# A change to a kernel

A Trainium2 kernel in Tile. Each change is traced through the code before it is run; then its result is given, and at the end why.

## The inputs

From the reference program:

~~~python
kernel_name = 'mk_conv_preact_d4_conv_nchw384_098fb3'
~~~

The reference program's inputs, by name, type and shape:

~~~text
x: float32 [8, 384, 32, 32]
L0_conv_in_proj_w: float32 [1536, 384]
L0_conv_conv_w: float32 [768, 3]
L0_conv_conv_b: float32 [768]
L0_conv_x_proj_w: float32 [56, 768]
L0_conv_dt_proj_w: float32 [768, 24]
L0_conv_dt_proj_b: float32 [768]
L0_conv_A_log: float32 [768, 16]
L0_conv_D: float32 [768]
L0_conv_out_proj_w: float32 [384, 768]
L1_conv_fft_filter: float32 [384, 8, 5]
L1_conv_w_in: float32 [384, 384]
L1_conv_w_dw: float32 [384, 1, 3, 3]
L1_conv_w_out: float32 [384, 192]
L2_conv_ln_w: float32 [384]
L2_conv_ln_b: float32 [384]
L2_conv_in_proj_w: float32 [1536, 384]
L2_conv_conv_w: float32 [768, 3]
L2_conv_conv_b: float32 [768]
L2_conv_x_proj_w: float32 [56, 768]
L2_conv_dt_proj_w: float32 [768, 24]
L2_conv_dt_proj_b: float32 [768]
L2_conv_A_log: float32 [768, 16]
L2_conv_D: float32 [768]
L2_conv_out_proj_w: float32 [384, 768]
L2_conv_mlp_w1: float32 [1536, 384]
L2_conv_mlp_b1: float32 [1536]
L2_conv_mlp_w2: float32 [384, 1536]
L2_conv_mlp_b2: float32 [384]
L3_conv_k: float32 [384, 1, 3, 3]
~~~

## The kernel

This version passes the check below.

~~~python
from collections import deque
from contextlib import ExitStack
import numpy as np
import concourse.bass as bass
import concourse.tile as tile
from concourse import mybir
from concourse._compat import with_exitstack
F32 = mybir.dt.float32
AF = mybir.ActivationFunctionType
ALU = mybir.AluOpType
PSUM = bass.MemoryType.PSUM
DRAM = bass.MemoryType.DRAM
P = 128
B, C, H, W = 8, 384, 32, 32
L = H * W
KC = C // P
DI = 2 * C
ND = DI // P
NS = 16
R = C // 16
DT0 = 2 * NS
RX = DT0 + 1 + R
T = 512
NCH = L // T
FF = 4 * C
NF = FF // P
Q96 = C // 4
PS = 8
GS = C // 32
GN_EPS = 1e-5
LN_EPS = 1e-5
E8 = 8
NSUB = 4
NQ = ND * NSUB
QUADS = [(k, s) for k in range(ND) for s in range(NSUB)]
NH = ND // 2
NEAR = [(k, m) for k in range(KC) for m in range(KC) if abs(k - m) <= 1]
AHEAD = 3
NDT = 7
NBANK = 3
SHARE = {"l0_": ((2, 2, 2, 2), (2, 2, 2, 2)), "l2_": ((2, 2, 2, 2), (2, 2, 2, 2))}
SET_EXP = "natural_log_exp_and_others"
def _flat(ap):
    return ap.rearrange("p a b -> p (a b)")
def _img(ap):
    return ap.rearrange("p (h w) -> p h w", w=W)
WAIT = "wait"
NEXT = "next"
EARLY = "early"
ROOM = {"l0_": (5.2, 3.0), "turn": (6.4, 3.0), "l2_": (6.4, 3.0)}
class Meter:
    def __init__(self, engine, work, key):
        self._engine, self._work, self._key = engine, work, key
    def __getattr__(self, name):
        call = getattr(self._engine, name)
        def counted(out_, *args, **kw):
            columns = 1
            for n in out_.shape[1:]:
                columns *= n
            self._work[self._key] += 0.1 + columns / 830
            return call(out_, *args, **kw)
        return counted
class Jobs:
    def __init__(self, work):
        self.work, self.jobs, self.needs = work, [], {}
        self.room = [0.0, 0.0]
    def add(self, kind, gen, first, last):
        self.jobs.append({"kind": kind, "gen": gen, "first": first, "last": last, "had": [], "got": None})
    def need(self, job):
        past, n = self.needs.get(job["kind"], ()), len(job["had"])
        return past[n] if n < len(past) else (1.0, 0.3)
    def piece(self, job):
        before = list(self.work)
        got = next(job["gen"], self)
        if got is WAIT:
            return False
        took = tuple(x - y for x, y in zip(self.work, before))
        job["had"].append(took)
        self.room = [x - y for x, y in zip(self.room, took)]
        job["got"] = got
        if got is self:
            self.needs[job["kind"]] = job["had"]
            self.jobs.remove(job)
        return True
    def in_order(self):
        return sorted(self.jobs, key=lambda job: job["last"])
    def begin(self, room):
        self.room = [max(min(x, y / 8), -y) + y for x, y in zip(self.room, room)]
        early = [job for job in self.in_order() if job["got"] is EARLY]
        for job in self.jobs:
            if job["got"] is NEXT:
                job["got"] = None
        if early:
            self.piece(early[0])
    def step(self, t, most=None):
        most = most and self.work[0] + most
        went = True
        while went and not (most and self.work[0] >= most):
            went = False
            for job in self.in_order():
                need = self.need(job)
                if job["got"] is None and job["first"] <= t and all(
                    y == 0 or x >= y - 0.1 for x, y in zip(self.room, need)
                ):
                    went = self.piece(job)
                    if went:
                        break
    def until(self, done):
        while not done():
            if not any(self.piece(job) for job in self.in_order()):
                raise RuntimeError("no job goes on")
@with_exitstack
def tile_conv_preact_d4(ctx: ExitStack, tc: tile.TileContext, a: dict, out: bass.AP):
    nc = tc.nc
    ctx.enter_context(tc.manual_schedule())
    const = ctx.enter_context(tc.tile_pool(name="const", bufs=1))
    dram = ctx.enter_context(tc.tile_pool(name="dram", bufs=1, space=DRAM))
    wk = ctx.enter_context(tc.tile_pool(name="wk", bufs=1))
    psg = ctx.enter_context(tc.tile_pool(name="psg", bufs=NBANK, space=PSUM))
    psa = ctx.enter_context(tc.tile_pool(name="psa", bufs=1, space=PSUM))
    psy = ctx.enter_context(tc.tile_pool(name="psy", bufs=1, space=PSUM))
    live = {"ps": 0, "dt": 0, "x": 0, "spm": False}
    work = [0.0, 0.0]
    jobs = Jobs(work)
    vector = Meter(nc.vector, work, 1)
    def mm(out_, lhsT, rhs, start=True, stop=True):
        columns = 1
        for n in rhs.shape[1:]:
            columns *= n
        work[0] += columns / 600
        nc.tensor.matmul(out_, lhsT, rhs, start=start, stop=stop)
    def ps_tile(name):
        while live["ps"] >= NBANK:
            yield WAIT
        live["ps"] += 1
        return psg.tile([P, 512], F32, tag="ps", name=name)
    def ps_done():
        live["ps"] -= 1
    def pipe(units, deep=2):
        flying = []
        units = deque(units)
        while units or flying:
            went = bool(flying)
            for f in list(flying):
                if f["stages"]:
                    f["stages"].popleft()(f["ps"])
                settle(f)
                if not f["stages"]:
                    flying.remove(f)
            if units and live["ps"] < NBANK and len(flying) < deep:
                went = True
                name, stages = units.popleft()
                live["ps"] += 1
                ps = psg.tile([P, 512], F32, tag="ps", name=name)
                stages[0](ps)
                f = {"stages": deque(stages[1:]), "ps": ps, "bank": True}
                settle(f)
                if f["stages"]:
                    flying.append(f)
            if units or flying:
                yield None if went else WAIT
    def settle(f):
        if f["bank"] and (not f["stages"] or f["stages"][0] is None):
            f["bank"] = False
            ps_done()
            if f["stages"]:
                f["stages"].popleft()
    def both(*stages):
        def run(ps):
            for stage in stages:
                stage(ps)
        return run
    act_set = {"now": None}
    def act(out_, in_, func, **kw):
        if func in (AF.Exp, AF.Ln):
            if act_set["now"] != "exp":
                nc.scalar.preload_act_table_set(SET_EXP)
                act_set["now"] = "exp"
        elif func not in (AF.Identity, AF.Copy, AF.Square, AF.Abs):
            act_set["now"] = func
        nc.scalar.activation(out_, in_, func, **kw)
    def exp_again():
        nc.scalar.preload_act_table_set(SET_EXP)
        act_set["now"] = "exp"
    def rsqrt(out_, in_, eps):
        act(out_, in_, AF.Ln, bias=eps)
        act(out_, out_, AF.Exp, scale=-0.5)
    gmat = const.tile([P, len(NEAR), P], F32, name="gmat")
    nc.sync.dma_start(gmat, a["c_group"].rearrange("q p c -> p q c"))
    sely = const.tile([P, NSUB, 32], F32, name="sely")
    nc.sync.dma_start(sely, a["c_sely"])
    selr = const.tile([P, NSUB, P], F32, name="selr")
    nc.sync.dma_start(selr, a["c_selr"])
    one_row = const.tile([RX, 1], F32, name="one_row")
    nc.sync.dma_start(one_row, a["c_one"])
    eps_gn = const.tile([P, 1], F32, name="eps_gn")
    nc.vector.memset(eps_gn, GN_EPS)
    eps_ln = const.tile([P, 1], F32, name="eps_ln")
    nc.vector.memset(eps_ln, LN_EPS)
    eye = const.tile([P, P], F32, name="eye")
    nc.sync.dma_start(eye, a["c_eye"])
    carry = const.tile([P, 4 * NQ], F32, name="carry")
    vec2 = const.tile([P, 48], F32, name="vec2")
    nc.sync.dma_start(vec2, a["l23_vec"])
    ln_w, ln_b, b1, b2 = (
        vec2[:, 0:3], vec2[:, 3:6], vec2[:, 6 : 6 + NF], vec2[:, 18:21],
    )
    dw3 = vec2[:, 21:48].rearrange("p (k t) -> p k t", t=9)
    ln_mean = const.tile([P, P], F32, name="ln_mean")
    nc.vector.memset(ln_mean, 1.0 / C)
    dAs = [psa.tile([P, T], F32, name=f"dA{j}") for j in range(4)]
    x_mid = dram.tile([B, C, L], F32, name="x_mid")
    def group_stats(block, all_read=lambda: None, between=None):
        st = wk.tile([P, KC, 2, 6], F32, tag="st", name="st", bufs=2)
        mv = wk.tile([P, KC, 2], F32, tag="mv", name="mv", bufs=2)
        for h in range(2):
            for k in range(KC):
                v, then = block(h, k)
                vector.bn_stats(st[:, k, h, :], v)
                then()
                if h == 1 and k == KC - 1:
                    all_read()
                yield between
        for k in range(KC):
            vector.bn_aggr(mv[:, k, :], _flat(st[:, k]))
        yield NEXT
        def group_mean(v):
            ps = yield from ps_tile("ps_gn")
            for m in range(KC):
                ks = [k for k, m_ in NEAR if m_ == m]
                for k in ks:
                    mm(
                        ps[:, m : m + 1],
                        gmat[:, NEAR.index((k, m)), :],
                        v[:, k, :],
                        start=k == ks[0],
                        stop=k == ks[-1],
                    )
            return ps[:, 0:KC].unsqueeze(2)
        ps = yield from group_mean(mv[:, :, 0:1])
        nmean = wk.tile([P, KC, 1], F32, tag="gnm", name="gnm", bufs=2)
        act(nmean, ps, AF.Copy, scale=-1.0)
        ps_done()
        dv = wk.tile([P, KC, 1], F32, tag="gdv", name="gdv", bufs=2)
        nc.gpsimd.tensor_add(dv, mv[:, :, 0:1], nmean)
        nc.gpsimd.tensor_mul(dv, dv, dv)
        nc.gpsimd.tensor_add(dv, dv, mv[:, :, 1:2])
        yield NEXT
        ps = yield from group_mean(dv)
        rstd = wk.tile([P, KC, 1], F32, tag="grstd", name="grstd", bufs=3)
        rsqrt(rstd, ps, eps_gn)
        ps_done()
        nbias = wk.tile([P, KC, 1], F32, tag="gnb", name="gnb", bufs=3)
        nc.gpsimd.tensor_mul(nbias, nmean, rstd)
        yield NEXT
        return rstd, nbias
    def group_norm(dst, src, k, stats):
        rstd, nbias = stats
        act(dst, src, AF.Identity, scale=rstd[:, k, :], bias=nbias[:, k, :])
    def load_rows(tile_, src, k=KC):
        nc.sync.dma_start(tile_, src.rearrange("(k p) l -> p k l", k=k))
    def load_mamba(pre):
        w = {}
        w["vec"] = wk.tile([P, ND, 4], F32, tag="w_vec", name="w_vec", bufs=2)
        nc.sync.dma_start(w["vec"], a[pre + "vec"])
        w["A"] = wk.tile([P, 4 * NQ], F32, tag="w_A", name="w_A", bufs=2)
        nc.sync.dma_start(w["A"], a[pre + "A"])
        w["in"] = wk.tile([P, KC, 2 * DI], F32, tag="w_in", name="w_in")
        for k in range(KC):
            nc.sync.dma_start(w["in"][:, k, :], a[pre + "in_proj"][k * P : (k + 1) * P, :])
        w["x"] = wk.tile([P, ND, RX], F32, tag="w_x", name="w_x")
        load_rows(w["x"], a[pre + "x_proj"], ND)
        w["dt"] = wk.tile([RX, DI], F32, tag="w_dt", name="w_dt")
        nc.sync.dma_start(w["dt"][DT0:RX, :], a[pre + "dt_proj"])
        nc.sync.dma_start(w["dt"][0:DT0, 0 : 2 * P], a["c_selbc"])
        act(w["A"], w["A"], AF.Exp)
        vector.tensor_scalar_mul(w["A"], w["A"], -1.0)
        return w
    def load_diagonal(w, pre):
        w["D"] = wk.tile([P, ND, P], F32, tag="w_D", name="w_D")
        nc.sync.dma_start(w["D"], a[pre + "D"].rearrange("d p q -> p d q"))
    def load_out(w, pre):
        w["out"] = wk.tile([P, ND, C], F32, tag="w_out", name="w_out")
        load_rows(w["out"], a[pre + "out_proj"], ND)
    def depthwise(pool, rows, todo):
        taps = [(n, t) for n in range(len(todo)) for t in range(9)]
        def diagonal(q):
            if q < len(taps):
                n, t = taps[q]
                d = pool.tile([P, rows], F32, tag="diag", name="diag", bufs=4)
                act(d[:rows], eye[:rows, :rows], AF.Copy, scale=todo[n][0][:, t : t + 1])
                return d[:rows]
        ready = deque(diagonal(q) for q in range(3))
        yield NEXT
        for q, (n, t) in enumerate(taps):
            if t == 0:
                ps = yield from ps_tile("ps_dw")
            _, window, take = todo[n]
            ready.append(diagonal(q + 3))
            mm(
                _img(ps[:rows]), ready.popleft(), window(t // 3, t % 3), start=t == 0,
                stop=t == 8,
            )
            if t == 8:
                take(ps[:rows])
                ps_done()
            if t % 3 == 2:
                yield
    def load_half(s):
        x = wk.tile([P, KC, T], F32, tag="xf", name="xf")
        load_rows(x, s["src"][s["b"], :, s["c"] * T : (s["c"] + 1) * T])
        return x
    def measure(s):
        blocks = [(h, k) for h in range(2) for k in range(KC)]
        loaded = {}
        def load(q):
            if q < len(blocks):
                h, k = blocks[q]
                x = loaded[h, k] = wk.tile([P, T], F32, tag="spm", name="xk", bufs=2)
                nc.sync.dma_start(
                    x, s["src"][s["b"], k * P : (k + 1) * P, h * T : (h + 1) * T]
                )
        live["spm"] = True
        load(0)
        load(1)
        yield NEXT
        def block(h, k):
            return loaded.pop((h, k)), lambda: load(blocks.index((h, k)) + 2)
        def all_read():
            live["spm"] = False
        s["stats"] = yield from group_stats(block, all_read, NEXT)
    def project(s, d, at):
        def run(ps):
            for k in range(KC):
                mm(
                    ps,
                    s["w"]["in"][:, k, at + d * P : at + (d + 1) * P],
                    s["xn"][:, k, :],
                    start=k == 0,
                    stop=k == KC - 1,
                )
        return run
    def gates(s, h):
        while "normed" not in s or (
            h == 0 and s["n"] > 0 and "half" not in chunks[s["n"] - 1]
        ):
            yield WAIT
        z = s["z", h] = wk.tile([P, NH, T], F32, tag="z", name="z", bufs=2)
        def evict(d):
            return lambda ps: act(z[:, d, :], ps, AF.Copy)
        yield from pipe(
            ("ps_z", [both(project(s, h * NH + d, DI), evict(d))]) for d in range(NH)
        )
        yield EARLY
        act(_flat(z), _flat(z), AF.Silu)
        exp_again()
        s["gates", h] = True
        yield
    def layer_norm(xn):
        ps = yield from ps_tile("ps_ln")
        for k in range(KC):
            mm(ps, ln_mean, xn[:, k, :], start=k == 0, stop=k == KC - 1)
        for k in range(KC):
            vector.tensor_sub(xn[:, k, :], xn[:, k, :], ps)
        ps_done()
        yield NEXT
        while live["spm"]:
            yield WAIT
        ps = yield from ps_tile("ps_lv")
        for k in range(KC):
            sq = wk.tile([P, T], F32, tag="spm", name="sq", bufs=2)
            act(sq, xn[:, k, :], AF.Square)
            mm(ps, ln_mean, sq, start=k == 0, stop=k == KC - 1)
        rsqrt(ps, ps, eps_ln)
        yield
        for k in range(KC):
            vector.scalar_tensor_tensor(
                xn[:, k, :], xn[:, k, :], ln_w[:, k : k + 1], ps, ALU.mult, ALU.mult
            )
        ps_done()
        yield NEXT
        for k in range(KC):
            act(xn[:, k, :], xn[:, k, :], AF.Identity, bias=ln_b[:, k : k + 1])
        yield NEXT
    def front(s):
        c, n = s["c"], s["n"]
        while n > 0 and ("gates", 1) not in chunks[n - 1]:
            yield WAIT
        xn = s["xn"] = load_half(s)
        if n % (B * NCH) == 0:
            layer_w[s["pre"]] = load_mamba(s["pre"])
        w = s["w"] = layer_w[s["pre"]]
        vec = w["vec"]
        yield NEXT
        for k in range(KC):
            group_norm(xn[:, k, :], xn[:, k, :], k, chunks[n - c]["stats"])
        yield NEXT
        if s["pre"] == "l2_":
            yield from layer_norm(xn)
        s["normed"] = True
        while n > 1 and "free" not in chunks[n - 2]:
            yield WAIT
        uh = s["u"] = [wk.tile([P, NH, T], F32, tag="u", name="u", bufs=4) for _ in range(2)]
        u = [uh[d // NH][:, d % NH, :] for d in range(ND)]
        if c < NCH - 1:
            s["xt"] = wk.tile([P, ND, 2], F32, tag="xt", name="xt")
        def tap(d):
            def run(ps):
                act(u[d], ps, AF.Identity, scale=vec[:, d, 2:3], bias=vec[:, d, 3:4])
                if c < NCH - 1:
                    act(s["xt"][:, d, :], ps[:, T - 2 : T], AF.Copy)
            return run
        def taps(d):
            def run(ps):
                for j in (1, 2):
                    vector.scalar_tensor_tensor(
                        u[d][:, j:T], ps[:, 0 : T - j], vec[:, d, 2 - j : 3 - j],
                        u[d][:, j:T], ALU.mult, ALU.add,
                    )
            return run
        yield from pipe(
            ("ps_in", [both(project(s, d, 0), tap(d), taps(d))]) for d in range(ND)
        )
        if c > 0:
            prev = chunks[n - 1]["xt"]
            hal = wk.tile([P, ND, 3], F32, tag="hal", name="hal")
            nc.gpsimd.tensor_mul(
                hal[:, :, 0:2], prev, vec[:, :, 0:1].to_broadcast([P, ND, 2])
            )
            nc.gpsimd.tensor_mul(hal[:, :, 2:3], prev[:, :, 1:2], vec[:, :, 1:2])
            nc.gpsimd.tensor_add(hal[:, :, 0:1], hal[:, :, 0:1], hal[:, :, 2:3])
            for h in range(2):
                nc.gpsimd.tensor_add(
                    uh[h][:, :, 0:2], uh[h][:, :, 0:2], hal[:, h * NH : (h + 1) * NH, 0:2]
                )
        yield EARLY
        for h in range(2):
            act(_flat(uh[h]), _flat(uh[h]), AF.Silu)
        exp_again()
        yield NEXT
        ps = yield from ps_tile("ps_x")
        for d in range(ND):
            mm(ps[:RX, :], w["x"][:, d, :], u[d], start=d == 0, stop=d == ND - 1)
        dbc = wk.tile([RX, T], F32, tag="dbc", name="dbc")
        act(dbc, ps[:RX, :], AF.Identity, bias=one_row)
        ps_done()
        yield NEXT
        bc = s["bc"] = wk.tile([P, 2, T], F32, tag="bc", name="bc", bufs=2)
        s["dt"], s["dud"] = {}, {}
        def spread(j):
            return both(
                lambda ps: mm(ps, w["dt"][0:DT0, j * P : (j + 1) * P], dbc[0:DT0, :]),
                lambda ps: act(bc[:, j, :], ps, AF.Copy),
            )
        def step_dt(d):
            got = {}
            def log(ps):
                mm(ps, w["dt"][DT0:RX, d * P : (d + 1) * P], dbc[DT0:RX, :])
                v = got["m"] = wk.tile([P, T], F32, tag="spm", name="spm", bufs=2)
                act(v, ps, AF.Abs)
                act(v, v, AF.Exp, scale=-1.0)
                act(v, v, AF.Ln, bias=1.0)
            def plus(ps):
                v = s["dt"][d] = wk.tile([P, T], F32, tag="dt", name="dt", bufs=NDT)
                vector.scalar_tensor_tensor(v, ps, 0.0, got["m"], ALU.max, ALU.add)
            def times_u(ps):
                v = got["du"] = wk.tile([P, T], F32, tag="du", name="du", bufs=2)
                nc.gpsimd.tensor_mul(v, s["dt"][d], u[d])
            def spill(ps):
                to = s["dud"][d] = dram.tile(
                    [NSUB * E8, 4, T], F32, tag="dud", name="dud", bufs=2 * ND
                )
                for j in range(4):
                    nc.sync.dma_start(to[:, j, :], got["du"][32 * j : 32 * (j + 1), :])
            return [both(log, plus), None, both(times_u, spill)]
        yield from pipe([("ps_bc", [spread(j)]) for j in range(2)])
        yield
        flying = []
        for d in range(ND):
            while live["dt"] >= NDT or live["spm"]:
                yield WAIT
            live["dt"] += 1
            flying.append(pipe([("ps_dt", step_dt(d))]))
            flying = [f for f in flying if next(f, f) is not f]
            yield NEXT
        while flying:
            flying = [f for f in flying if next(f, f) is not f]
            yield NEXT
    def begin(s, i):
        k, sub = QUADS[i]
        t = s["g", i] = wk.tile([P, 4, T], F32, tag="g", name="g", bufs=AHEAD + 1)
        nc.sync.dma_start(
            _flat(t),
            s["dud"][k][E8 * sub : E8 * (sub + 1)].rearrange("e j t -> e (j t)")
            .unsqueeze(0).to_broadcast([NS, E8, 4 * T]),
        )
    def times(s, i):
        for j in (0, 2):
            g = s["g", i][:, j : j + 2, :]
            nc.gpsimd.tensor_mul(
                g, g, s["bc"][:, 0, :].unsqueeze(1).to_broadcast([P, 2, T])
            )
    def decay(s, i):
        k, sub = QUADS[i]
        for j in range(4):
            rows = slice(32 * j, 32 * (j + 1))
            mm(dAs[j], selr[rows, sub, :], s["dt"][k][rows, :])
        if sub == NSUB - 1:
            live["dt"] -= 1
        for j in range(4):
            act(dAs[j], dAs[j], AF.Exp, scale=s["w"]["A"][:, 4 * i + j : 4 * i + j + 1])
    def scan(s, i):
        g = s["g", i]
        own = SHARE[s["pre"]][s["c"]][i % NSUB]
        for j in range(4):
            q = 4 * i + j
            nc.vector.tensor_tensor_scan(
                dAs[j] if j < own else g[:, j, :],
                dAs[j],
                g[:, j, :],
                0.0 if s["c"] == 0 else carry[:, q : q + 1],
                ALU.mult,
                ALU.add,
            )
            if j < own:
                if s["c"] < NCH - 1:
                    nc.vector.tensor_copy(carry[:, q : q + 1], dAs[j][:, T - 1 : T])
                nc.vector.tensor_mul(g[:, j, :], dAs[j], s["bc"][:, 1, :])
        if s["c"] < NCH - 1:
            nc.vector.tensor_copy(
                carry[:, 4 * i + own : 4 * i + 4].unsqueeze(2), g[:, own:4, T - 1 : T]
            )
        g = g[:, own:4, :]
        nc.gpsimd.tensor_mul(
            g, g, s["bc"][:, 1, :].unsqueeze(1).to_broadcast([P, 4 - own, T])
        )
    def gather(s, i):
        k, sub = QUADS[i]
        if sub == 0:
            s["y", k] = psy.tile([P, T], F32, tag="y", name="y")
        y = s["y", k]
        g = s.pop(("g", i))
        for j in range(4):
            mm(y[32 * j : 32 * (j + 1), :], sely[:, sub, :], g[:, j, :], sub == 0, False)
        if sub == NSUB - 1:
            u = s["u"][k // NH][:, k % NH, :]
            mm(y, s["w"]["D"][:, k, :], u, start=False)
            nc.vector.tensor_mul(u, y, s["z", k // NH][:, k % NH, :])
            if k == NH - 1:
                s["half"] = True
    def out_proj(s):
        while live["x"] == 3 or s["n"] > 0 and "ended" not in chunks[s["n"] - 1]:
            yield WAIT
        live["x"] += 1
        x = s["x"] = wk.tile([P, KC, T], F32, tag="x", name="x", bufs=3)
        load_rows(x, s["src"][s["b"], :, s["c"] * T : (s["c"] + 1) * T])
        last = s["pre"] == "l2_"
        if last:
            while "done" not in chunks[B * NCH - 1]:
                yield WAIT
            if p2 is None:
                open_p2()
            s["weights"] = weights()
            s["t"] = [p2.tile([P, T], F32, tag="t", name="t", bufs=3) for _ in range(KC)]
        def part(m, h):
            def run(ps):
                for d in range(h * NH, (h + 1) * NH):
                    mm(
                        ps, s["w"]["out"][:, d, m * P : (m + 1) * P],
                        s["u"][h][:, d % NH, :], start=d == 0, stop=d == ND - 1,
                    )
            return run
        def stages(m):
            if last:
                return [part(m, 0), both(part(m, 1), lambda ps: act(s["t"][m], ps, AF.Copy))]
            return [
                part(m, 0),
                both(part(m, 1), lambda ps: vector.tensor_add(x[:, m, :], ps, x[:, m, :])),
            ]
        yield from pipe(("ps_out", stages(m)) for m in range(KC))
        s["free"] = True
    def finish(s):
        yield from out_proj(s)
        t = NQ * s["n"]
        if s["n"] == B * NCH - 1:
            load_out(layer_w["l2_"], "l2_")
        if s["pre"] == "l2_":
            yield from mlp(s)
        s["ended"] = True
        if s["pre"] == "l2_":
            if s["c"] == NCH - 1:
                jobs.add("layer3", layer3(s), 0, t + 3 * NQ - 1)
        elif s["c"] == NCH - 1:
            until = 2 * NQ + 3 if s["n"] == B * NCH - 1 else 3 * NQ - 2
            jobs.add("layer1", layer1(s), 0, t + until)
    p2 = None
    ph = ExitStack()
    p1 = ph.enter_context(tc.tile_pool(name="p1", bufs=1))
    w1in = p1.tile([P, KC, C], F32, name="w1in")
    w1out = p1.tile([Q96, 2, C], F32, name="w1out")
    w1dw = p1.tile([Q96, 4, 9], F32, name="w1dw")
    dft = p1.tile([P, P], F32, name="dft")
    idft = p1.tile([P, P], F32, name="idft")
    gain = p1.tile([P, C], F32, name="gain")
    tp = p1.tile([Q96, 4, H + 2, W + 2], F32, name="tp")
    def load_layer1():
        load_rows(w1in, a["l1_w_in"])
        load_rows(w1out, a["l1_w_out"], 2)
        load_rows(w1dw, a["l1_w_dw"], 4)
        nc.sync.dma_start(dft, a["c_dft"])
        nc.sync.dma_start(idft, a["c_idft"])
        filt = p1.tile([40, C], F32, tag="tpix", name="filt", bufs=2)
        spread = p1.tile([40, P], F32, tag="tpix", name="spread", bufs=2)
        nc.sync.dma_start(filt, a["l1_filter"])
        nc.sync.dma_start(spread, a["c_spread"])
        yield
        ps = yield from ps_tile("ps_gain")
        mm(ps[:, :C], spread, filt)
        yield
        vector.tensor_copy(gain, ps[:, :C])
        ps_done()
        nc.gpsimd.memset(tp.rearrange("p k h w -> p (k h w)"), 0.0)
        yield
    def patch_pair(xl, hb, pp):
        got = {}
        def pixels(ps):
            for k in range(KC):
                mm(ps[:, :C], xl[:, k, pp, :], w1in[:, k, :], start=k == 0, stop=k == KC - 1)
            got["t"] = p1.tile([P, C], F32, tag="tpix", name="tpix", bufs=2)
            act(got["t"], ps[:, :C], AF.Copy)
        def frequencies(ps):
            mm(ps[:, :C], dft, got["t"])
        def filtered(ps):
            vector.tensor_mul(got["t"], ps[:, :C], gain)
        def back(ps):
            for j in range(4):
                mm(
                    ps[:Q96, j * P : (j + 1) * P], got["t"][:, j * Q96 : (j + 1) * Q96], idft
                )
            for j in range(4):
                act(
                    tp[:, j, 1 + PS * hb : 1 + PS * (hb + 1),
                       1 + 2 * PS * pp : 1 + 2 * PS * (pp + 1)],
                    ps[:Q96, j * P : (j + 1) * P].rearrange("p (h w) -> p h w", w=2 * PS),
                    AF.Copy,
                )
        return pixels, both(frequencies, filtered), back
    def layer1(s):
        b = s["b"]
        x = [chunks[s["n"] - 1]["x"], s["x"]]
        gn = yield from group_stats(lambda h, k: (x[h][:, k, :], lambda: None))
        for hb in range(H // PS):
            xl = p1.tile([P, KC, 2, P], F32, tag="xl", name="xl")
            for k in range(KC):
                group_norm(
                    xl[:, k].rearrange("p g (h w) -> p h g w", w=2 * PS),
                    x[hb // 2][:, k, hb % 2 * 256 : (hb % 2 + 1) * 256].rearrange(
                        "p (h g w) -> p h g w", g=2, w=2 * PS
                    ),
                    k,
                    gn,
                )
            yield NEXT
            for stages in zip(*(patch_pair(xl, hb, pp) for pp in range(2))):
                yield from pipe(("ps_t", [stage]) for stage in stages)
                yield NEXT
        for hf in range(2):
            gate = p1.tile([Q96, 2, 512], F32, tag="acc", name="gate")
            def some(j):
                def window(dy, dx):
                    return tp[:, j, 16 * hf + dy : 16 * hf + dy + 16, dx : dx + W]
                def take(ps):
                    if j < 2:
                        act(gate[:, j, :], ps, AF.Copy)
                    else:
                        vector.tensor_mul(gate[:, j - 2, :], ps, gate[:, j - 2, :])
                return w1dw[:, j, :], window, take
            yield from depthwise(p1, Q96, [some(j) for j in range(2)])
            yield EARLY
            act(_flat(gate), _flat(gate), AF.Gelu)
            exp_again()
            yield from depthwise(p1, Q96, [some(j) for j in range(2, 4)])
            yield NEXT
            def outward(m):
                def run(ps):
                    for j in range(2):
                        mm(
                            ps, w1out[:, j, m * P : (m + 1) * P], gate[:, j, :],
                            start=j == 0, stop=j == 1,
                        )
                xc = x[hf][:, m, :]
                return [both(run, lambda ps: vector.tensor_add(xc, ps, xc))]
            yield from pipe(("ps_o1", outward(m)) for m in range(KC))
            yield
            rows = slice(hf * 512, (hf + 1) * 512)
            nc.sync.dma_start(x_mid[b, :, rows].rearrange("(k p) l -> p k l", p=P), x[hf])
        live["x"] -= NCH
        s["done"] = True
    TH = T // 2
    NFH = NF // 2
    xp = None
    def open_p2():
        nonlocal p2, xp
        ph.close()
        p2 = ph.enter_context(tc.tile_pool(name="p2", bufs=1))
        xp = p2.tile([P, H + 2, W + 2], F32, name="xp")
        nc.gpsimd.memset(_flat(xp), 0.0)
    def weights():
        parts = [a["l2_mlp_w1"][f : f + 2].rearrange("f p k q -> p f k q") for f in range(0, NF, 2)]
        parts += [
            a["l2_mlp_w2"][m][:, g * NFH : (g + 1) * NFH, :]
            for m in range(KC)
            for g in range(2)
        ]
        parts = deque(parts + parts)
        loaded = deque()
        def more():
            if parts:
                w = p2.tile([P, NFH, P], F32, tag="mw", name="mw", bufs=4)
                part = parts.popleft()
                to = w if len(part.shape) == 3 else w.rearrange("p (f k) q -> p f k q", f=2)
                nc.sync.dma_start(to, part)
                loaded.append(w)
        for _ in range(4):
            more()
        return loaded, more
    def mlp(s):
        x = s["x"]
        loaded, more = s["weights"]
        first = True
        def take():
            nonlocal first
            if not first:
                more()
            first = False
            return loaded.popleft()
        for half in range(2):
            cols = slice(half * TH, (half + 1) * TH)
            h1 = p2.tile([P, NF, TH], F32, tag="h1", name="h1")
            def up(f):
                def run(q):
                    def run_q(ps):
                        if q == 0:
                            now[0] = take()
                        cols_q = slice(q * TH, (q + 1) * TH)
                        for k in range(KC):
                            mm(
                                ps[:, cols_q], now[0][:, q * KC + k, :],
                                s["t"][k][:, cols], start=k == 0, stop=k == KC - 1,
                            )
                        act(
                            h1[:, f + q, :], ps[:, cols_q], AF.Identity,
                            bias=b1[:, f + q : f + q + 1],
                        )
                    return run_q
                now = [None]
                return [run(0), run(1)]
            yield from pipe([("ps_up", up(f)) for f in range(0, NF, 2)], deep=1)
            yield EARLY
            for q in range(2):
                part = _flat(h1[:, q * NFH : (q + 1) * NFH, :])
                act(part, part, AF.Gelu)
            exp_again()
            yield NEXT
            def down(m):
                def sum_up(g, third):
                    def run(ps):
                        if third == 0:
                            now[0] = take()
                        for f in range(third * KC, (third + 1) * KC):
                            mm(
                                ps[:, :TH], now[0][:, f, :], h1[:, g * NFH + f, :],
                                start=g == 0 and f == 0, stop=g == 1 and f == NFH - 1,
                            )
                    return run
                now = [None]
                def add(ps):
                    xc = x[:, m, cols]
                    vector.scalar_tensor_tensor(
                        xc, ps[:, :TH], b2[:, m : m + 1], xc, ALU.add, ALU.add
                    )
                return [sum_up(0, 0), sum_up(0, 1), sum_up(1, 0), both(sum_up(1, 1), add)]
            yield from pipe([("ps_dn", down(m)) for m in range(KC)], deep=1)
    def layer3(s):
        b = s["b"]
        x = [chunks[s["n"] - 1]["x"], s["x"]]
        gn = yield from group_stats(lambda h, k: (x[h][:, k, :], lambda: None))
        for k in range(KC):
            for h in range(2):
                group_norm(
                    xp[:, 1 + 16 * h : 17 + 16 * h, 1 : W + 1], _img(x[h][:, k, :]), k, gn
                )
            for hf in range(2):
                rows = slice(hf * 512, (hf + 1) * 512)
                def window(dy, dx):
                    return xp[:, 16 * hf + dy : 16 * hf + dy + 16, dx : dx + W]
                def take(ps):
                    acc = p2.tile([P, T], F32, tag="acc", name="acc")
                    vector.tensor_add(acc, ps, x[hf][:, k, :])
                    nc.sync.dma_start(out[b, k * P : (k + 1) * P, rows], acc)
                yield from depthwise(p2, P, [(dw3[:, k, :], window, take)])
        live["x"] -= NCH
    layer_w = {}
    chunks = [
        {"pre": pre, "src": src, "b": b, "c": c, "n": (q * B + b) * NCH + c}
        for q, (pre, src) in enumerate((("l0_", a["x"]), ("l2_", x_mid)))
        for b in range(B)
        for c in range(NCH)
    ]
    steps = [(s, i) for s in chunks for i in range(NQ)]
    total = len(steps)
    jobs.add("measure", measure(chunks[0]), 0, 0)
    jobs.add("front0", front(chunks[0]), 0, 0)
    jobs.add("gates", gates(chunks[0], 0), 0, 1)
    jobs.add("load", load_layer1(), 0, 2)
    jobs.until(lambda: ("gates", 0) in chunks[0])
    load_diagonal(layer_w["l0_"], "l0_")
    jobs.until(lambda: not jobs.jobs)
    load_out(layer_w["l0_"], "l0_")
    for t in range(AHEAD):
        begin(*steps[t])
    times(*steps[0])
    decay(*steps[0])
    for t in range(total):
        s, i = steps[t]
        n = s["n"]
        later = chunks[n + 1] if n + 1 < len(chunks) else None
        if i == 0:
            jobs.add("gates", gates(s, 1), t + 1, t + 8)
            if s["c"] == 0 and n + NCH < len(chunks):
                jobs.add("measure", measure(chunks[n + NCH]), t, t + NQ + 4)
            if later:
                jobs.add("front%d" % (later["pre"] == "l2_"), front(later), t + 3, t + 14)
                jobs.add("gates", gates(later, 0), t + 13, t + NQ + 2)
        if i == 3 and n == B * NCH:
            load_diagonal(s["w"], s["pre"])
        if i % (NH * NSUB) == NSUB:
            jobs.until(lambda: ("gates", i // (NH * NSUB)) in s)
        if t + 1 < total:
            times(*steps[t + 1])
        scan(s, i)
        jobs.begin(ROOM["turn" if n == B * NCH else s["pre"]])
        jobs.step(t, 2.0)
        if t > 0:
            p, q = steps[t - 1]
            gather(p, q)
            if q == NQ - 1:
                end = 10 if p["pre"] == "l0_" else 23 if p["c"] == 0 else 16
                jobs.add("end%d" % (p["pre"] == "l2_"), finish(p), t + 1, t + end)
        if t + AHEAD < total:
            p, q = steps[t + AHEAD]
            jobs.until(lambda: p.get("dud", {}).get(QUADS[q][0]))
            begin(p, q)
        jobs.step(t)
        if t + 1 < total:
            decay(*steps[t + 1])
    gather(*steps[-1])
    jobs.add("end1", finish(steps[-1][0]), 0, total)
    jobs.until(lambda: not jobs.jobs)
    ph.close()
def _constants():
    ch = np.arange(C) // GS
    group = (ch[:, None] == ch[None, :]) / GS
    y, x = np.meshgrid(np.arange(PS), np.arange(PS), indexing="ij")
    rows, spread = [], []
    for l in range(PS // 2 + 1):
        for k in range(PS):
            phase = 2 * np.pi * (k * y + l * x) / PS
            own = l in (0, PS // 2)
            if own and k in (0, PS // 2):
                basis = [np.cos(phase) / PS]
            elif own and k > PS // 2:
                continue
            else:
                basis = [np.sqrt(2) * f(phase) / PS for f in (np.cos, np.sin)]
            e = np.zeros((PS, PS // 2 + 1))
            e[k, l] += 0.5 if own else 1.0
            e[-k % PS if own else k, l] += 0.5 if own else 0.0
            for v in basis:
                rows.append(v)
                spread.append(e.reshape(-1))
    basis = np.stack(rows)
    both = np.zeros((2, PS * PS, PS, 2, PS))
    for i in range(2):
        both[i, :, :, i, :] = basis
    both = both.reshape(P, P)
    spread = np.concatenate([np.stack(spread)] * 2)
    selbc = np.zeros((DT0, 2, NS, E8))
    sely = np.zeros((NS, E8, NSUB, 32))
    selr = np.zeros((4, NSUB, E8, NSUB, NS, E8))
    for n in range(NS):
        for j in range(2):
            selbc[j * NS + n, j, n, :] = 1.0
        for e in range(E8):
            for s in range(NSUB):
                sely[n, e, s, E8 * s + e] = 1.0
                selr[:, s, e, s, n, e] = 1.0
    one = np.zeros((RX, 1))
    one[DT0] = 1.0
    f = np.float32
    return {
        "c_group": np.stack(
            [group[k * P : (k + 1) * P, m * P : (m + 1) * P] for k, m in NEAR]
        ).astype(f),
        "c_dft": np.ascontiguousarray(both.T).astype(f),
        "c_idft": both.astype(f),
        "c_spread": np.ascontiguousarray(spread.T).astype(f),
        "c_selbc": selbc.reshape(DT0, 2 * P).astype(f),
        "c_sely": sely.reshape(P, NSUB, 32).astype(f),
        "c_selr": selr.reshape(P, NSUB, P).astype(f),
        "c_one": one.astype(f),
        "c_eye": np.eye(P, dtype=f),
    }
def _blocks(v, p=P):
    v = v.reshape(-1, p, v.shape[1] if v.ndim > 1 else 1)
    return np.ascontiguousarray(v.transpose(1, 0, 2))
def kernel(**inputs):
    import concourse.bacc as bacc
    from concourse.bass_utils import run_bass_kernel_spmd
    g = {k: np.asarray(v) for k, v in inputs.items()}
    def t(v):
        return np.ascontiguousarray(v.T)
    arrays = {"x": np.ascontiguousarray(g["x"].reshape(B, C, L))}
    for n, pre in (("l0_", "L0_conv_"), ("l2_", "L2_conv_")):
        for m in ("in_proj", "out_proj"):
            arrays[n + m] = t(g[f"{pre}{m}_w"])
        xw = g[f"{pre}x_proj_w"]
        arrays[n + "x_proj"] = t(np.concatenate([xw[R:], np.zeros((1, DI), xw.dtype), xw[:R]]))
        arrays[n + "dt_proj"] = np.concatenate(
            [g[f"{pre}dt_proj_b"].reshape(1, DI), t(g[f"{pre}dt_proj_w"])]
        )
        arrays[n + "vec"] = np.concatenate(
            [_blocks(g[pre + m]) for m in ("conv_w", "conv_b")], axis=2
        )
        arrays[n + "D"] = np.stack([np.diag(v) for v in g[pre + "D"].reshape(ND, P)])
        arrays[n + "A"] = np.ascontiguousarray(
            g[pre + "A_log"].reshape(ND, 4, NSUB, E8, NS).transpose(4, 3, 0, 2, 1)
        ).reshape(P, 4 * NQ)
    arrays["l1_w_in"] = t(g["L1_conv_w_in"])
    arrays["l1_w_out"] = t(g["L1_conv_w_out"])
    arrays["l1_w_dw"] = np.ascontiguousarray(g["L1_conv_w_dw"].reshape(C, 9))
    arrays["l1_filter"] = t(g["L1_conv_fft_filter"].reshape(C, 40))
    arrays["l2_mlp_w1"] = np.ascontiguousarray(
        g["L2_conv_mlp_w1"].reshape(NF, P, KC, P).transpose(0, 3, 2, 1)
    )
    arrays["l2_mlp_w2"] = np.ascontiguousarray(
        g["L2_conv_mlp_w2"].reshape(KC, P, NF, P).transpose(0, 3, 2, 1)
    )
    arrays["l23_vec"] = np.concatenate(
        [
            _blocks(v).reshape(P, -1)
            for v in (
                g["L2_conv_ln_w"],
                g["L2_conv_ln_b"],
                g["L2_conv_mlp_b1"],
                g["L2_conv_mlp_b2"],
                g["L3_conv_k"].reshape(C, 9),
            )
        ],
        axis=1,
    )
    arrays.update(_constants())
    nc = bacc.Bacc("TRN2", target_bir_lowering=False, num_devices=1)
    aps = {
        k: nc.dram_tensor(f"in_{k}", v.shape, mybir.dt.from_np(v.dtype), kind="ExternalInput").ap()
        for k, v in arrays.items()
    }
    out = nc.dram_tensor("out_0", (B, C, L), F32, kind="ExternalOutput").ap()
    with tile.TileContext(nc) as tc:
        tile_conv_preact_d4(tc, aps, out)
    r = run_bass_kernel_spmd(nc, [{f"in_{k}": v for k, v in arrays.items()}], core_ids=[0])
    return r.results[0]["out_0"].reshape(B, C, H, W)
~~~

## The check

Each version is built for the chip and then run in the instruction-level simulator with its race detector on. The run must end, and the outputs must be finite and agree with the reference within bounds. A version can fail by a data race, a semaphore race, a deadlock, NaN or inf, wrong values, a read of memory that it has not written, or a refusal by the build. The simulator fills memory that was never written with NaN and refuses most reads of bytes that still belong to an earlier tile. Tile gives a tile its slot at its first write; tiles of one tag take their slots in the order in which the code first writes them, while other ready work may be reordered; a deadlock over slots is found when the kernel is built.

## Change 1, to the kernel above

~~~diff
--- before.py
+++ after.py
@@ -105,9 +105,10 @@
                     went = self.piece(job)
                     if went:
                         break
-    def until(self, done):
+    def until(self, done, kind=None):
         while not done():
-            if not any(self.piece(job) for job in self.in_order()):
+            late = [job for job in self.in_order() if job["kind"] == kind]
+            if not any(self.piece(job) for job in late + self.in_order()):
                 raise RuntimeError("no job goes on")
 @with_exitstack
 def tile_conv_preact_d4(ctx: ExitStack, tc: tile.TileContext, a: dict, out: bass.AP):
@@ -119,7 +120,7 @@
     psg = ctx.enter_context(tc.tile_pool(name="psg", bufs=NBANK, space=PSUM))
     psa = ctx.enter_context(tc.tile_pool(name="psa", bufs=1, space=PSUM))
     psy = ctx.enter_context(tc.tile_pool(name="psy", bufs=1, space=PSUM))
-    live = {"ps": 0, "dt": 0, "x": 0, "spm": False}
+    live = {"ps": 0, "dt": 0, "x": 0, "spm": 0}
     work = [0.0, 0.0]
     jobs = Jobs(work)
     vector = Meter(nc.vector, work, 1)
@@ -320,14 +321,16 @@
                 nc.sync.dma_start(
                     x, s["src"][s["b"], k * P : (k + 1) * P, h * T : (h + 1) * T]
                 )
-        live["spm"] = True
+        while live["spm"]:
+            yield WAIT
+        live["spm"] = 2
         load(0)
         load(1)
         yield NEXT
         def block(h, k):
             return loaded.pop((h, k)), lambda: load(blocks.index((h, k)) + 2)
         def all_read():
-            live["spm"] = False
+            live["spm"] = 0
         s["stats"] = yield from group_stats(block, all_read, NEXT)
     def project(s, d, at):
         def run(ps):
@@ -384,7 +387,7 @@
         yield NEXT
     def front(s):
         c, n = s["c"], s["n"]
-        while n > 0 and ("gates", 1) not in chunks[n - 1]:
+        while n > 0 and ("gates", 1) not in chunks[n - 1] or "stats" not in chunks[n - c]:
             yield WAIT
         xn = s["xn"] = load_half(s)
         if n % (B * NCH) == 0:
@@ -579,8 +582,8 @@
             ]
         yield from pipe(("ps_out", stages(m)) for m in range(KC))
         s["free"] = True
+        jobs.add("end%d" % last, finish(s), 0, NQ * (s["n"] + 1) + 18)
     def finish(s):
-        yield from out_proj(s)
         t = NQ * s["n"]
         if s["n"] == B * NCH - 1:
             load_out(layer_w["l2_"], "l2_")
@@ -589,10 +592,9 @@
         s["ended"] = True
         if s["pre"] == "l2_":
             if s["c"] == NCH - 1:
-                jobs.add("layer3", layer3(s), 0, t + 3 * NQ - 1)
+                jobs.add("layer3", layer3(s), 0, t + 2 * NQ + 14)
         elif s["c"] == NCH - 1:
-            until = 2 * NQ + 3 if s["n"] == B * NCH - 1 else 3 * NQ - 2
-            jobs.add("layer1", layer1(s), 0, t + until)
+            jobs.add("layer1", layer1(s), 0, t + NQ + 8)
     p2 = None
     ph = ExitStack()
     p1 = ph.enter_context(tc.tile_pool(name="p1", bufs=1))
@@ -826,16 +828,17 @@
         n = s["n"]
         later = chunks[n + 1] if n + 1 < len(chunks) else None
         if i == 0:
-            jobs.add("gates", gates(s, 1), t + 1, t + 8)
+            jobs.add("gates1", gates(s, 1), t + 1, t + 4)
             if s["c"] == 0 and n + NCH < len(chunks):
                 jobs.add("measure", measure(chunks[n + NCH]), t, t + NQ + 4)
             if later:
-                jobs.add("front%d" % (later["pre"] == "l2_"), front(later), t + 3, t + 14)
-                jobs.add("gates", gates(later, 0), t + 13, t + NQ + 2)
+                jobs.add("front%d" % (later["pre"] == "l2_"), front(later), t + 2, t + 6)
+                jobs.add("gates0", gates(later, 0), t + 13, t + NQ - 3)
         if i == 3 and n == B * NCH:
             load_diagonal(s["w"], s["pre"])
         if i % (NH * NSUB) == NSUB:
-            jobs.until(lambda: ("gates", i // (NH * NSUB)) in s)
+            h = i // (NH * NSUB)
+            jobs.until(lambda: ("gates", h) in s, "gates%d" % h)
         if t + 1 < total:
             times(*steps[t + 1])
         scan(s, i)
@@ -845,17 +848,18 @@
             p, q = steps[t - 1]
             gather(p, q)
             if q == NQ - 1:
-                end = 10 if p["pre"] == "l0_" else 23 if p["c"] == 0 else 16
-                jobs.add("end%d" % (p["pre"] == "l2_"), finish(p), t + 1, t + end)
+                jobs.add("out%d" % (p["pre"] == "l2_"), out_proj(p), t + 1, t + 3)
         if t + AHEAD < total:
             p, q = steps[t + AHEAD]
-            jobs.until(lambda: p.get("dud", {}).get(QUADS[q][0]))
+            jobs.until(
+                lambda: p.get("dud", {}).get(QUADS[q][0]), "front%d" % (p["pre"] == "l2_")
+            )
             begin(p, q)
         jobs.step(t)
         if t + 1 < total:
             decay(*steps[t + 1])
     gather(*steps[-1])
-    jobs.add("end1", finish(steps[-1][0]), 0, total)
+    jobs.add("out1", out_proj(steps[-1][0]), 0, total)
     jobs.until(lambda: not jobs.jobs)
     ph.close()
 def _constants():
~~~

### Trace

1. The hunks, in order.
- `until` gains `kind`, which puts jobs of that kind first.
- `live["spm"]` becomes a number. `measure` waits for it, sets it to 2, and clears it to 0 (tag `spm`, 2 slots).
- `front` also waits for `"stats"` in `chunks[n - c]`.
- `out_proj` becomes a job of its own and adds `finish`.
- Deadlines of `layer3`, `layer1`, gates, front, out and end move. `front` may start at t+2 instead of t+3.
- Gate jobs become `gates0` and `gates1`. The last chunk adds `out1`.
- No tile shape, pool size, operand or engine instruction changes.

2. `until`: can the doubled list step a finished job? `any` stops at the first True, and a finishing generator returns True, so the removed job is not reached again in that pass. A job answering WAIT is tried twice, which only resumes its loop. `layer1` and the final call pass no kind, so `late` is empty. The lambda over `h` is consumed before `h` changes. Closed.

3. Startup: `measure(chunks[0])` and `front0` both have deadline 0, and the sort is stable, so measure goes first. It takes spm=2, loads blocks 0 and 1, runs six blocks, clears the flag and stores `stats`. The front then passes its new wait. `n == 0` makes the gates part false, and Python reads the condition as (n>0 and no gates) or no stats, as needed. `layer_w["l0_"]` exists once gates 0 is done.

4. Tag `spm`: can an unread `got["m"]` block a measure? The dt loop leaves one `m` whose `plus` is not yet emitted, and the loop then waits while spm is held. If a measure began there, `xk` 1 would need that slot, and its `bn_stats` on Vector would precede `plus`. So the start time of measure matters. It is added at i=0 with first=t, and its first piece does no metered work. Once recorded, its need is (0,0), so the unbounded `jobs.step(t)` at i=0 always takes it. For a middle trip, n=10 with t=240: front(10) came from chunk 9 with deadline 222 instead of 230. Its dt loop needs `dt` slots freed at k=0..4 of chunk 9, the last by the decay at i=18. It therefore ends before t=240 unless room starves it, and the new deadline ranks it higher than before. front(11) has first 242, and if its dt loop meets the flag set at 240 it waits before any `m` is flying. A forced `until` leaves that order intact. Nothing here is less protected than before.

5. Can the new measure wait lock? It waits only while another measure holds the flag. Holders of `spm` wait for nothing up to `all_read`, which comes before `group_mean` asks for a bank. They are 48 steps apart, and the front of that pair needs the earlier stats, so an old one is driven through. Closed.

6. `out_proj` split: what orders `ended`, weights and `x`? out_proj(n) waits for `"ended"` of n-1, now set by the separate end job. At n=15, `load_out(layer_w["l2_"])` rewrites the one `w_out` slot inside finish(15), which is added only after all out_proj(15) matmuls are emitted. out_proj(16) waits for `ended` of 15, so `w["out"]` exists under that name. `s["weights"]` and the three `t` tiles are made after the preceding mlp ended, hence `mw` (4) and `t` (3) have no outstanding user. `free` is set before the end job is added, and the job is added before the generator returns, so the final `until(not jobs.jobs)` never sees an empty list early.

7. `x`, 3 slots: chunks 14 and 15 take two and chunk 16 the third. out_proj(16) then waits for `"done"` in chunk 15. layer1(15) needs no further `x`, finishes and subtracts 2, after which `open_p2` closes p1 with no layer1 job left. out_proj(n) for a later odd chunk waits at `live["x"] == 3` until the earlier layer is done, so two layer1 or two layer3 jobs never share `tp`, `xl`, `xp` or `diag`. Closed by the count.

8. Earlier front: are single-slot tiles still free? `xf`: front(n+1) loads after gates1(n) is done. gates0(n) has deadline t-3 against t+4 for gates1(n), so it leads both `in_order` and the early list. An `until` for `front0` falls back to the same order when the front waits. `z`: gates0 of the later chunk needs `half`, set at i=11 by `gather`. gates1 has first t+1, and a forced piece at i=0 comes after `gather` of step 23 in program order. `u`: the `free` wait of n-2 stands before the four-slot allocation. `bc` (2) of n+1 reuses that of n-1, whose scans, like the begins that read the `dud` of n-1, are all emitted before chunk n reaches i=0.

9. Stats tiles, since layer1 now runs earlier: `grstd` and `gnb` have 3 slots. Live at most are the pair's stats until front(c=1) has normalised, the next measure's stats, and one layer's. That is three, and step 7 excludes a second layer. `gnm`, `gdv`, `st` and `mv` have 2 slots for one measure plus one layer, and the new wait keeps out a second measure's block phase. The sum fits even when layer1 reaches its rstd before the front does.

10. Layer turn: front(16) in chunk 15 rewrites `w_in`, `w_x` and `w_dt` after gates1(15). The last reader, front(15), has deadline 14*24+6=342 and must deliver `dud[5]` by about step 377 through the `until`. front(16) starts at 362 or later, and front(15) sorts ahead with only dt pieces left. x_mid for measure(16), run in chunk 14, was written by layer1 of batch 0 many chunks earlier. For batch 7, measure(30) comes at chunk 28. Reads follow writes in program order, and Tile tracks them.

11. PSUM: banks are 3+4+1=8, unchanged. `ps_tile` waits at 3, and holders such as depthwise, mlp and the dt pipe have work to emit. A front may be held on spm, but measure's block phase needs no bank, so the flag clears. The Trainium skill's page PSUM — Partial Sum Buffer makes two engines on one bank and quadrant an error. The tiles and Tile's dependencies there are as before. Each mm group still starts with no other group open in its bank, apart from the unchanged quadrant grouping in `gather`.

12. Weighing: the change reorders emission and adds waits. The riskiest spot is a measure starting between `log` and `plus` of a front, which would lock Vector. It is held off by measure's zero-need first piece at i=0 and by the earlier front deadline. The exact room figures are not traced for every step, which leaves some doubt. The forecast is that every check is met.

Verdict before the run: it passes the check (chance of passing: 79 in 100).

### Result

The version deadlocked.

~~~text
DeadlockException: Deadlock detected!
Tile dbc_4341 (needed by I-4342, InstActivation from kernel.py::182) is waiting for a slot of tag 'dbc' (without tag= or offset=, a tile's tag is its name) of pool 'wk' (bufs=1); all of that tag's slots are held by dbc_4022.
If the tiles on a line above must be live at the same time, raise bufs= for their tag or give some of them another tag.
  line 973, in kernel: with tile.TileContext(nc) as tc:
~~~

## Trying a fix

`dbc_4341`, written by the `activation` in `act`, needs the one `dbc` slot that `dbc_4022` holds. Every `log` of a front reads its `dbc`, six per chunk, one per dt pass. So the next front wrote its `dbc` before the earlier front had emitted its last `log`; on TensorE that `log` follows matmuls that need the later front. The new front waits only for `gates` and `stats`. A dt loop rests at each NEXT and waits while `measure` holds `spm`, while the later front goes on. Start t+2, the earlier `out_proj` that sets `free`, and `until` preferring both fronts of kind `front0` likely let it overtake. The repair must order the fronts. Waiting at the top, not at `dbc`, also protects `w_dt`, which front(16) reloads.

~~~diff
--- before.py
+++ after.py
@@ -388,5 +388,7 @@
     def front(s):
         c, n = s["c"], s["n"]
-        while n > 0 and ("gates", 1) not in chunks[n - 1] or "stats" not in chunks[n - c]:
+        while n > 0 and (
+            ("gates", 1) not in chunks[n - 1] or "logged" not in chunks[n - 1]
+        ) or "stats" not in chunks[n - c]:
             yield WAIT
         xn = s["xn"] = load_half(s)
@@ -487,4 +489,5 @@
             flying = [f for f in flying if next(f, f) is not f]
             yield NEXT
+        s["logged"] = True
         while flying:
             flying = [f for f in flying if next(f, f) is not f]
~~~

`logged` is set after the six passes of the dt loop, so each reader of the old `dbc` and `w_dt` precedes the new write as long as no pass found all banks taken and left its `log` to `while flying`. The wait cannot lock: a front held by `spm` is released by `measure`, and its own six `dt` tiles stay below `NDT`. No space is added. A later front start shifts other jobs, and a second overtaking among single-slot tiles could still show, though the traced `xf`, `z`, `bc` and `grstd` orders hold. Chance of passing: 80 in 100.

The patched version passed the check.

The run confirms that ordering the fronts lets the version pass; it was not run on a chip. The fault is cured with more order than needed: a wait before `ps_x` would guard `dbc`, whereas this one also holds back the load, norm and in-projection overlap. The early wait helps `w_dt` at front(16) alone. "The new front waits only for `gates` and `stats`" is false: it also waits for `"free"` of n-2. That the `log` stands on TensorE behind matmuls that need the later front is inferred; the message names only the slot and its holder.

## Why change 1 failed

The first write of a tile in a single-slot tag waits until the reads of the earlier tile are done, so under `tc.manual_schedule()`, where each engine issues its instructions in the order written, a read of the earlier tile that is emitted later, behind work on its engine that needs the new one, can never run. With the pool's `bufs=1`, and tiles of one tag first written in the order of the code, putting those reads first is the code's own duty. No line did it for `dbc` before the change either: the later `first`, the later deadline and the resulting pacing likely kept the fronts apart.

On a chip. The build stops while the instructions are being ordered, so no program exists and nothing reaches a chip.

The trace in hindsight. Step 8 went wrong. It asked whether single-slot tiles are still free under the earlier front, checked `xf`, and went on to `z`, `u`, `bc` and `dud`, never naming `dbc = wk.tile([RX, T], F32, tag="dbc", name="dbc")`, which has no `bufs=` of its own.

Step 4 came near: it let front(n) be unfinished if "room starves it", then followed only the `spm` slots and concluded "Nothing here is less protected than before". Its hazard between `log` and `plus` does not exist, since `both(log, plus)` emits the two in one piece; step 12 spent its doubt on that spot.

Step 4 also treated sorting ahead as finishing ahead. The `return False` for `WAIT` in `piece`, which `until` calls inside `any(...)`, lets a later front overtake, and `step` passes over a job whose `got` is NEXT or whose need exceeds the room. "A forced `until` leaves that order intact" is therefore unsupported: `until` goes on to the next job when the preferred front waits, and it ignores `first`.

Step 10 rests on the same assumption for `w_dt`, and its "front(16) starts at 362 or later" does not bind `until`, which can step that job as soon as it is added at step 360. No run shows a fault there, and the patched version orders that reload too.

Step 2 is wrong in a detail that decides nothing: `layer1` never calls `until`; the calls without a kind are the two at startup and the final one.

To carry over. When a change starts one generator job earlier or gives it a nearer deadline, list every tile the job writes, those of single-slot tags above all, and find the explicit wait that puts the last read of the tile whose slot it takes first. A place in the sorted job list is no such wait when a job that waits, rests at NEXT or lacks room can be overtaken.
